# A change to a kernel

A Trainium2 kernel in raw Bass. Each change is traced through the code before it is run; then its result is given, and at the end why.

## The inputs

From the reference program:

~~~python
kernel_name = 'mk_seq_preln_d2_jaxref_r8_4417a1'
~~~

The reference program's inputs, by name, type and shape:

~~~text
L0_attn_x: float32 [2, 1024, 128]
L0_attn_ln1_g: float32 [2, 128]
L0_attn_ln1_b: float32 [2, 128]
L0_attn_ln2_g: float32 [2, 128]
L0_attn_ln2_b: float32 [2, 128]
L0_attn_wq: float32 [2, 128, 128]
L0_attn_bq: float32 [2, 128]
L0_attn_wk: float32 [2, 128, 128]
L0_attn_bk: float32 [2, 128]
L0_attn_wv: float32 [2, 128, 128]
L0_attn_bv: float32 [2, 128]
L0_attn_wo: float32 [2, 128, 128]
L0_attn_w1: float32 [2, 128, 512]
L0_attn_b1: float32 [2, 512]
L0_attn_w2: float32 [2, 512, 128]
L0_ffn_wqkv: float32 [2, 128, 1536]
L0_ffn_q_scale: float32 [2, 64]
L0_ffn_k_scale: float32 [2, 64]
L0_ffn_wo: float32 [2, 512, 128]
L0_ffn_ln_g: float32 [2, 128]
L0_ffn_ln_b: float32 [2, 128]
L0_ffn_w1: float32 [2, 128, 682]
L0_ffn_b1: float32 [2, 682]
L0_ffn_w2: float32 [2, 341, 128]
L0_ffn_b2: float32 [2, 128]
L1_attn_qkv_w: float32 [128, 384]
L1_attn_qkv_b: float32 [384]
L1_attn_rq_w: float32 [128, 32]
L1_attn_rq_b: float32 [32]
L1_attn_rkv_w: float32 [128, 64]
L1_attn_rkv_b: float32 [64]
L1_attn_rout_w: float32 [32, 128]
L1_attn_rout_b: float32 [128]
L1_attn_out_w: float32 [128, 128]
L1_attn_out_b: float32 [128]
L1_attn_gl_w: float32 [8, 1]
L1_attn_gr_w: float32 [8, 1]
L1_ffn_Wr: float32 [128, 64]
L1_ffn_br: float32 [64]
L1_ffn_Wup: float32 [64, 128, 32]
L1_ffn_bup: float32 [64, 32]
L1_ffn_Wgate: float32 [64, 128, 32]
L1_ffn_bgate: float32 [64, 32]
L1_ffn_Wdown: float32 [64, 32, 128]
L1_ffn_bdown: float32 [64, 128]
~~~

## The kernel

This version passes the check below. Parts that the changes do not touch are left out, as marked.

~~~python
from contextlib import ExitStack
import numpy as np
import concourse.bass as bass
from concourse import mybir
P = 128
T = 2048
SEQ = 1024
NB = T // SEQ
NT = T // P
TPS = SEQ // P
CH = 512
NCH = T // CH
LAYERS = 2
EPS = 1e-5
NEG = -1e30
FFN_HID = int(P * 4 * 2 / 3)
FFN_BLOCKS = [(0, 128), (128, 128), (256, FFN_HID - 256)]
LAT = 64
POOL = SEQ // LAT
# ... lines 20 to 26 left out
BROAD = 192
# ... lines 28 to 30 left out
U16 = mybir.dt.uint16
ALU = mybir.AluOpType
ACT = mybir.ActivationFunctionType
AX = mybir.AxisListType.X
ds = bass.ds
def build(nc, a, out):
    ctx = ExitStack()
    with ctx, nc.allow_non_contiguous_dma(reason="biases as columns, one element per partition"):
        def sb(name, shape, dt=F32, stack=ctx):
            return stack.enter_context(nc.sbuf_tensor(name, shape, dt))
        groups = {}
        def sems(phase, names, stack=ctx):
            if (phase, stack) not in groups:
                groups[phase, stack] = [stack.enter_context(nc.semaphore(f"{phase}_{n}")) for n in names.split()]
            return groups[phase, stack]
# ... lines 46 to 52 left out
        def chain(eng, sem, base=0):
            count = [0]
            def step(ins):
                count[0] += 1
                ins.then_inc(sem, 1)
                eng.wait_ge(sem, base + count[0])
            return step
        psb = ctx.enter_context(nc.psum_tensor("psb", [P, 8, CH], F32))
        X = sb("X", [P, T])
        H = sb("H", [P, T])
        XL = sb("XL", [P, T])
        ident = sb("ident", [P, P])
        identb = sb("identb", [P, P], BF16)
# ... lines 66 to 68 left out
        bank = [psb[:, i, :] for i in range(8)]
        def cs(c):
            return slice(c * CH, (c + 1) * CH)
        loaded, turned, kept, made = sems("start", "loaded turned kept made")
# ... lines 73 to 76 left out
                def _(sp):
                    sp.dma_start(ident[:], a["c_ident"]).then_inc(loaded, 16)
                    sp.dma_start(xtok[:], a["L0_attn_x"].rearrange("b (n p) d -> p (b n) d", p=P)).then_inc(loaded, 16)
# ... lines 80 to 93 left out
                def _(pe):
                    pe.wait_ge(loaded, 32)
                    for c in range(NCH):
                        for j in range(4):
                            last = pe.transpose(psb[:, c, j * P:(j + 1) * P], xtok[:, 4 * c + j, :], ident[:])
                        last.then_inc(turned, 1)
# ... lines 100 to 116 left out
                        def _(sp):
                            total[0] = loads(sp, loaded)
                            sp.wait_ge(loaded, total[0])
# ... lines 120 to 181 left out
                def _(pe):
                    for c in range(NCH):
                        for j, w in enumerate(weights):
                            last = pe.matmul(bank[c], w, sources[j][:, cs(c)], start=(j == 0), stop=(j == len(weights) - 1))
                        last.then_inc(summed, 1)
                @block.vector
                def _(dve):
                    for c in range(NCH):
                        dve.wait_ge(summed, c + 1)
                        dve.tensor_tensor(dst[:, cs(c)], dst[:, cs(c)], bank[c], ALU.add).then_inc(added, 1)
            clear(g)
        def full_attention(tag, Q, KH, KL, V, scale, result, bias):
            KB = SEQ // P
            units = [(n, h) for n in range(NT) for h in range(2)]
            NU = len(units)
            NP = 4
# ... lines 198 to 212 left out
                    def _(pool):
                        for u in range(NU):
                            p = pr[:, u % NP, :]
                            pool.wait_ge(exped, u + 1)
                            pool.wait_ge(inverted, u + 1)
                            pool.tensor_tensor(p, p, rs[:, u % 2:u % 2 + 1].broadcast_to([P, SEQ]), ALU.mult).then_inc(scaled, 1)
# ... lines 219 to 317 left out
        def window_attention(tag, Q, K, V, VS, masks, prs, pt, scale):
            HW = SEQ // 2 // 64
            groups = [(b, half, j) for b in range(NB) for half in range(2) for j in range(4)]
            NG = len(groups)
            NP = len(prs)
            g = (scored, maxed, negated, exped, inverted, scaled, turned, kept_a, kept_v, mixed, normed) = sems(
                "windows", "scored maxed negated exped inverted scaled turned kept_a kept_v mixed normed")
            with ExitStack() as st:
# ... lines 326 to 334 left out
                with nc.Block() as block:
                    @block.gpsimd
                    def _(pool):
                        for n in range(NG):
                            p = prs[n % NP]
                            pool.wait_ge(inverted, n + 1)
                            pool.wait_ge(exped, n + 1)
                            pool.tensor_tensor(p, p, rs[:, n % 2, :].unsqueeze(2).broadcast_to([P, HW, P]), ALU.mult).then_inc(scaled, 1)
                    @block.tensor
                    def _(pe):
                        def scores(n):
# ... lines 346 to 354 left out
                            for k in range(HW // 2):
                                for odd in range(2):
                                    for h in range(2):
# ... lines 358 to 360 left out
                                        last = pe.matmul(psb[64 * odd:64 * odd + 64, 2 * (n % 2) + h, k * P:(k + 1) * P], Q[r, j, q:q + 64],
                                                         K[r, j, o:o + P], start=False, stop=True, tile_position=(64 * h, 64 * odd),
                                                         skip_group_check=True)
# ... lines 364 to 372 left out
                        def mix(n):
                            b, half, j = groups[n]
# ... lines 375 to 456 left out
        def local_maxima(tag, Q, KM, masks, ends, first, MT):
            NG = 2 * NT
            g = scored, maxed, split, turned, moved, cleared = sems("maxima", "scored maxed split turned moved cleared")
            with ExitStack() as st:
                mx = sb(f"{tag}_mx", [P, NT, 4, 4], stack=st)
                parts = sb(f"{tag}_parts", [P, 2, 4, 8, 4], BF16, stack=st)
                rest = sb(f"{tag}_rest", [P, 2, 4, 4], stack=st)
                def sview(k):
# ... lines 465 to 468 left out
                with nc.Block() as block:
                    @block.tensor
                    def _(pe):
# ... lines 472 to 480 left out
                        def scores(k):
                            n, half = divmod(k, 2)
# ... lines 483 to 493 left out
                            for c in range(4):
                                for j in range(4):
                                    r = slice(32 * j, 32 * j + 32)
                                    x = t * P + 32 * c
                                    last = pe.matmul(sview(k)[32 * c:32 * c + 32, j, :, :], Q[r, n * P + 32 * c:n * P + 32 * c + 32],
                                                     KM[r, 2 * half:2 * half + 2, b, x:x + WIDE], start=False, stop=True,
                                                     tile_position=(32 * j, 32 * c), skip_group_check=True)
# ... lines 501 to 518 left out
                    def _(dve):
# ... lines 520 to 523 left out
                        for k in range(NG):
                            n, half = divmod(k, 2)
# ... lines 526 to 532 left out
                    def _(pool):
                        pool.memset(parts[:], 0.0).then_inc(cleared, 1)
                        pool.wait_ge(cleared, 1)
                        for n in range(NT):
                            step = chain(pool, split, 5 * n)
                            pool.wait_ge(maxed, 2 * n + 2)
                            if n >= 2:
                                pool.wait_ge(turned, n - 1)
# ... lines 541 to 547 left out
        def local_attention(tag, K, QM, VM, MT, masks, minus, ident2, halves, scale, result, bias, own, total):
            NG = 2 * NT
            NP = 3
            g = scored, exped, mixed, cleared, added, swapped, biased, inverted, normed = sems(
                "local", "scored exped mixed cleared added swapped biased inverted normed")
            with ExitStack() as st:
                pt = sb(f"{tag}_pt", [P, NP, 4, 2, BROAD], stack=st)
                sums = sb(f"{tag}_sums", [P, 2, P], stack=st)
                sview = psb[:, 0:4, 0:2 * BROAD].rearrange("p j (u x) -> p j u x", u=2)
                def vview(n, c):
                    return psb[:, 4 + 2 * (n % 2) + c, 0:2 * BROAD].rearrange("p (v x) -> p v x", v=2)
                with nc.Block() as block:
                    @block.gpsimd
                    def _(pool):
                        pool.memset(own, 0.0)
                        pool.memset(total, 0.0).then_inc(cleared, 1)
                    @block.tensor
                    def _(pe):
                        def scores(k, side):
                            n, half = divmod(k, 2)
                            b, t = divmod(n, TPS)
                            if k:
                                pe.wait_ge(exped, 2 * k - 1 + side)
                            for e in range(2):
                                for c in range(2):
                                    for j in (2 * side, 2 * side + 1):
                                        r = slice(32 * j, 32 * j + 32)
                                        o = sview[64 * c:64 * c + 64, j, :, :].rearrange("p u (e x) -> p u e x", x=64)[:, :, 0:3:2, :]
                                        pe.matmul(o, ident2[r, e, :], masks[r, e, :, :].unsqueeze(1).broadcast_to([32, 2, 2, 64]),
                                                  start=(e == 0), stop=False, tile_position=(32 * j, 64 * c), skip_group_check=True)
                            for u in range(2):
                                for c in range(2):
                                    for j in (2 * side, 2 * side + 1):
                                        r = slice(32 * j, 32 * j + 32)
                                        q = t * P + 64 * c
                                        pe.matmul(sview[64 * c:64 * c + 64, j, u, :], minus[r, 2 * half + u, :], MT[r, b, q:q + BROAD], start=False, stop=False,
                                                  tile_position=(32 * j, 64 * c), skip_group_check=True)
                            for c in range(2):
                                for j in (2 * side, 2 * side + 1):
                                    r = slice(32 * j, 32 * j + 32)
                                    q = n * P + 64 * c
                                    last = pe.matmul(sview[64 * c:64 * c + 64, j, :, :], K[r, q:q + 64], QM[r, 2 * half:2 * half + 2, q:q + BROAD],
                                                     start=False, stop=True, tile_position=(32 * j, 64 * c), skip_group_check=True)
                            last.then_inc(scored, 1)
                        def mix(k):
                            n, half = divmod(k, 2)
                            pe.wait_ge(exped, 2 * k + 2)
                            if n >= 2 and half == 0:
                                pe.wait_ge(added, 8 * (n - 1))
                            for u in range(2):
                                h = 2 * half + u
                                for c in range(2):
                                    for j in range(4):
                                        r = slice(64 * c, 64 * c + 64)
                                        last = pe.matmul(vview(n, c)[32 * j:32 * j + 32, half, :], VM[r, n, h * P + 32 * j:h * P + 32 * j + 32],
                                                         pt[r, k % NP, j, u, :], start=(h == 0), stop=(h == 3), tile_position=(64 * c, 32 * j),
                                                         skip_group_check=True)
                            last.then_inc(mixed, 1)
# ... lines 606 to 613 left out
                    def _(act):
                        for k in range(NG):
                            for side in range(2):
                                two = slice(2 * side, 2 * side + 2)
                                act.wait_ge(scored, 2 * k + side + 1)
                                if k >= NP:
                                    act.wait_ge(mixed, k - NP + 1)
                                act.activation(pt[:, k % NP, two, :, :], sview[:, two, :, :], ACT.Exp, scale=scale).then_inc(exped, 1)
                    @block.vector
                    def _(dve):
                        dve.wait_ge(cleared, 1)
                        for n in range(NT):
                            dve.wait_ge(mixed, 2 * n + 2)
# ... lines 627 to 644 left out
        HEADS, DH = 2, 64
        layer_norm("n0", X, H)
        with ExitStack() as st:
# ... lines 648 to 656 left out
            with nc.Fori(0, LAYERS) as l:
                def row(name, l=l):
                    return a[name][ds(l, 1), :]
                def loads(sp, sem, l=l):
                    parts = [(rot[:], a["c_rot"])]
# ... lines 662 to 675 left out
                with ExitStack() as sa:
# ... lines 677 to 684 left out
                    with ExitStack() as sc, nc.Block() as block:
# ... lines 686 to 703 left out
                        def _(dve):
                            def rest(n):
# ... lines 706 to 725 left out
                        def _(pool):
                            for n in range(2 * NCH):
                                c, h = divmod(n, 2)
                                pool.wait_ge(k_upper, n + 1)
                                pool.tensor_tensor(KL[:, h, cs(c)], kf[:, h, :], KH[:, h, cs(c)], ALU.subtract).then_inc(k_rest, 1)
# ... lines 731 to 747 left out
                with ExitStack() as sa, nc.Block() as block:
# ... lines 749 to 766 left out
                    def _(act):
                        act.wait_ge(scaled, 1)
                        for u in range(4 * NCH):
                            act.wait_ge(hid_rdy, u + 1)
                            if u >= 2:
                                act.wait_ge(hid_out, u - 1)
                            act.activation(sg[:, u % 2, :], bank[u % 4], ACT.Sigmoid, bias=bhs[:, u % 4:u % 4 + 1],
                                           scale=1.702).then_inc(sig_rdy, 1)
# ... lines 775 to 790 left out
        HEADS, DH = 8, 64
        HD = HEADS * DH
        with ExitStack() as st:
# ... lines 794 to 802 left out
            mask = sb("F_mask", [P, 2, CH], BF16, stack=st)
            def row(name, l):
# ... lines 805 to 810 left out
            def ffn_weights(l):
                parts = [(w1[:], a["L0_ffn_w1"][ds(l, 1)].rearrange("a p n -> (a p) n")),
# ... lines 813 to 828 left out
            with nc.Fori(0, LAYERS) as l:
# ... lines 830 to 847 left out
                        def _(sp, l=l):
                            issue(sp, loaded, ffn_weights(l))
                            for n in range(NT):
                                sp.wait_ge(v_kept, n + 1)
                                if n + 1 < NT:
                                    sp.dma_start(VS[0:HALF, n + 1, :, :], V[HALF:P, n, :, :]).then_inc(v_moved, 16)
                                sp.dma_start(VS[HALF:P, n, :, :], V[0:HALF, n, :, :]).then_inc(v_moved, 16)
                            sp.wait_ge(loaded, 16 * FFN_LOADS)
                            sp.wait_ge(v_moved, 16 * (2 * NT - 1))
# ... lines 857 to 987 left out
                with ExitStack() as sa, nc.Block() as block:
# ... lines 989 to 993 left out
                    def _(pe):
# ... lines 995 to 999 left out
                        for u in range(NU):
# ... lines 1001 to 1004 left out
                            pe.matmul(psb[0:m, 2 * (u % 2), :], w1[:, FFN_HID + o:FFN_HID + o + m], XL[:, cs(c)], start=True, stop=True).then_inc(g_rdy, 1)
                            pe.matmul(psb[0:m, 2 * (u % 2) + 1, :], w1[:, o:o + m], XL[:, cs(c)], start=True, stop=True).then_inc(a_rdy, 1)
# ... lines 1007 to 1010 left out
                    def _(act):
                        for u in range(NU):
                            j = u % NJ
                            m = FFN_BLOCKS[j][1]
                            act.wait_ge(g_rdy, u + 1)
                            if u >= 2:
                                act.wait_ge(hid_out, u - 1)
                            act.activation(gl[0:m, u % 2, :], psb[0:m, 2 * (u % 2), :], ACT.Gelu, bias=bag[0:m, 3 + j:4 + j]).then_inc(gelu_rdy, 1)
# ... lines 1019 to 1033 left out
                            if u > NJ and u % NJ == 1:
                                add(u // NJ - 1)
                        add(NCH - 1)
                clear(g)
        HEADS, DH = 16, 8
        LH = 4
        LD = LH * DH
        with ExitStack() as st:
# ... lines 1042 to 1070 stand in the diff
                for d, s in parts:
                    sp.dma_start(d, s).then_inc(sem, 16)
                return 16 * len(parts)
            layer_norm("n5", X, XL, loads=loads, add=H)
            with ExitStack() as sa:
                QN = sb("G_Q", [P, T], stack=sa)
                KN = sb("G_KN", [P, T], stack=sa)
                QM = sb("G_QM", [P, 4, T + P], stack=sa)
                KM = sb("G_K", [P, 4, NB, P + SEQ], stack=sa)
# ... lines 1080 to 1087 stand in the diff
                        sp.dma_start(bits[:].bitcast(U16), a["c_bits"]).then_inc(loaded, 16)
                        sp.wait_ge(loaded, 16)
                    @block.tensor
                    def _(pe):
                        for c in range(NCH):
                            o = 4 * (c % 2)
                            for i, out_ in enumerate((q_out, k_out)):
                                if c >= 2:
                                    pe.wait_ge(out_, c - 1)
                                pe.matmul(bank[o + i], wqkv[:, i * P:(i + 1) * P], XL[:, cs(c)], start=True, stop=True).then_inc(qk_rdy, 1)
                            if c >= 2:
                                pe.wait_ge(v_out, 4 * (c - 1))
                            for j in range(4):
# ... lines 1101 to 1109 stand in the diff
                            b, x = divmod(c * CH, SEQ)
                            dve.wait_ge(k_out, c + 1)
                            for h in range(4):
                                dve.tensor_scalar(KM[:, h, b, P + x:P + x + CH], KN[:, cs(c)], rows[:, h:h + 1], None, ALU.mult)
                            for h in range(2, 4):
                                last = dve.tensor_scalar(QM[:, h, cs(c)], QN[:, cs(c)], rows[:, h:h + 1], None, ALU.mult)
                            last.then_inc(masked, 1)
                            if c == 0:
                                dve.tensor_scalar(GL[:], same[:], gl[:, 0:1], None, ALU.mult)
                                dve.tensor_scalar(GR[:], same[:], gr[:, 0:1], None, ALU.mult)
                    @block.gpsimd
                    def _(pool):
                        for c in range(NCH):
                            pool.memset(VM[:, 4 * c:4 * c + 4, :], 0.0).then_inc(zeroed, 1)
                        for c in range(NCH):
                            pool.wait_ge(q_out, c + 1)
                            pool.tensor_tensor(QM[:, 0:2, cs(c)], QN[:, cs(c)].unsqueeze(1).broadcast_to([P, 2, CH]),
                                               rows[:, 0:2].unsqueeze(2).broadcast_to([P, 2, CH]), ALU.mult)
                        pool.wait_ge(zeroed, NCH)
# ... lines 1129 to 1135 left out
                    def _(act):
                        for c in range(NCH):
                            o = 4 * (c % 2)
                            act.wait_ge(qk_rdy, 2 * c + 1)
                            act.activation(QN[:, cs(c)], bank[o], ACT.Identity, bias=bqkv[:, 0:1]).then_inc(q_out, 1)
                            act.wait_ge(qk_rdy, 2 * c + 2)
                            act.activation(KN[:, cs(c)], bank[o + 1], ACT.Identity, bias=bqkv[:, 1:2]).then_inc(k_out, 1)
                            act.wait_ge(v_rdy, c + 1)
                            act.wait_ge(zeroed, c + 1)
# ... lines 1145 to 1152 stand in the diff
                local_maxima("G2", QN, KM, bits[:, 0:64].rearrange("p (e n) -> p e n", e=2),
                             lambda v: v.rearrange("p u (e x) -> p u e x", x=32)[:, :, 0:5:4, :],
                             bits[:, at[1]:at[2]].rearrange("p (c x) -> p c x", c=4), MT)
# ... lines 1156 to 1267 stand in the diff
                R = sb("G_R", [P, T], stack=sa)
                gt = sb("G_gt", [P, T], stack=sa)
                D = sb("G_D", [P, T], stack=sa)
# ... lines 1271 to 1277 stand in the diff
                        pe.matmul(bank[4 + c], GR[:], R[:, cs(c)], start=False, stop=True).then_inc(gate_rdy, 1)
                    for c in range(NCH):
                        pe.wait_ge(mixd, c + 1)
                        pe.matmul(bank[c], wout[:], D[:, cs(c)], start=True, stop=True).then_inc(out_rdy, 1)
                @block.vector
                def _(dve):
                    for c in range(NCH):
                        dve.wait_ge(rem_rdy, c + 1)
                        dve.tensor_scalar(R[:, cs(c)], bank[c], brout[:, 0:1], None, ALU.add).then_inc(rem, 1)
                    dve.wait_ge(rem, NCH)
                    for c in range(NCH):
                        dve.tensor_tensor(D[:, cs(c)], LT[:, cs(c)], R[:, cs(c)], ALU.subtract).then_inc(diff, 1)
# ... lines 1290 to 1301 left out
                def _(act):
                    for c in range(NCH):
                        act.wait_ge(gate_rdy, c + 1)
                        act.activation(gt[:, cs(c)], bank[4 + c], ACT.Sigmoid).then_inc(gate, 1)
# ... lines 1306 to 1592 left out
                def _(sp):
                    with sp.Fori(1, PAIRS) as i:
                        for o in range(2):
                            sp.wait_ge(down_n, (2 * i + o - 1) * NCH)
                            issue(sp, load[o], down_weights(2 * i + o, o))
# ... lines 1598 to 1653 left out
        with ExitStack() as st, nc.Block() as block:
            xtok = sb("ytok", [P, NT, P], stack=st)
            @block.tensor
            def _(pe):
                for c in range(NCH):
                    for j in range(4):
                        n = 4 * c + j
                        last = pe.transpose(psb[:, c, j * P:(j + 1) * P], X[:, n * P:(n + 1) * P], ident[:])
                    last.then_inc(turned, 1)
            @block.vector
            def _(dve):
                for c in range(NCH):
                    dve.wait_ge(turned, c + 1)
                    dve.tensor_copy(xtok[:, 4 * c:4 * c + 4, :], bank[c].rearrange("p (j n) -> p j n", n=P)).then_inc(kept, 1)
            @block.sync
            def _(sp):
                o = out.rearrange("b (n p) d -> p (b n) d", p=P)
                for c in range(NCH):
                    sp.wait_ge(kept, c + 1)
                    sp.dma_start(o[:, 4 * c:4 * c + 4, :], xtok[:, 4 * c:4 * c + 4, :]).then_inc(stored, 16)
                sp.wait_ge(stored, 16 * NCH)
def constants():
# ... lines 1676 to 1684 left out
    half = np.arange(0, 64, 2).astype(f)
    inv = (f(1.0) / (f(10000.0) ** (half / f(64)))).astype(f)
# ... lines 1687 to 1703 left out
    x = np.arange(WIDE)[None, :]
    ends = np.r_[0:32, P:WIDE]
    own = (x >= i) & (x < P + i)
    row = np.arange(P)[:, None]
    parts = [np.where(own[:, ends], f(0), f(NEG))]
    parts += [np.where(own & (x >= P - 32 * b), f(0), f(NEG)) for b in range(4)]
    x = np.r_[0:64, P:BROAD][None, :]
    parts += [np.where((x > i + 32 * e) & (x <= P + i + 32 * e), f(0), f(NEG)) for e in range(2)]
    parts += [np.where((row % 32 < 12) & (row % 4 == h), f(-1), f(0)).repeat(64, 1) for h in range(4)]
# ... lines 1713 to 1722 stand in the diff
    c["c_ranks"] = np.tile(np.arange(1, NGRP + 1).astype(f), (E, 1))
    return {k: np.ascontiguousarray(v) for k, v in c.items()}
_INS = ['L0_attn_x', 'L0_attn_ln1_g', 'L0_attn_ln1_b', 'L0_attn_ln2_g', 'L0_attn_ln2_b', 'L0_attn_wq', 'L0_attn_bq', 'L0_attn_wk',
        'L0_attn_bk', 'L0_attn_wv', 'L0_attn_bv', 'L0_attn_wo', 'L0_attn_w1', 'L0_attn_b1', 'L0_attn_w2', 'L0_ffn_wqkv',
        'L0_ffn_q_scale', 'L0_ffn_k_scale', 'L0_ffn_wo', 'L0_ffn_ln_g', 'L0_ffn_ln_b', 'L0_ffn_w1', 'L0_ffn_b1', 'L0_ffn_w2',
        'L0_ffn_b2', 'L1_attn_qkv_w', 'L1_attn_qkv_b', 'L1_attn_rq_w', 'L1_attn_rq_b', 'L1_attn_rkv_w', 'L1_attn_rkv_b',
        'L1_attn_rout_w', 'L1_attn_rout_b', 'L1_attn_out_w', 'L1_attn_out_b', 'L1_attn_gl_w', 'L1_attn_gr_w', 'L1_ffn_Wr',
        'L1_ffn_br', 'L1_ffn_Wup', 'L1_ffn_bup', 'L1_ffn_Wgate', 'L1_ffn_bgate', 'L1_ffn_Wdown', 'L1_ffn_bdown']
# ... lines 1731 to 1747 left out
~~~

## The check

Each version is built for the chip and then run in the instruction-level simulator with its race detector on. The run must end, and the outputs must be finite and agree with the reference within bounds. A version can fail by a data race, a semaphore race, a deadlock, NaN or inf, wrong values, a read of memory that it has not written, or a refusal by the build. The simulator fills memory that was never written with NaN and refuses most reads of bytes that still belong to an earlier tile. The race detector takes semaphore waits and drains, with what follows from them, as order. Queue order serves between TensorE's matmuls and transposes, except in the row-tile case below; on another engine it does not order a compute instruction's write after an earlier compute instruction's read, whatever the distance. It also counts as data races, when nothing orders them, two engines on one PSUM bank and 32-partition quadrant, reads included; two matmuls from different row tiles of one tiling mode into one bank and quadrant; and two Pool instructions in which different Q7 cores both read or both write the same 16 partitions, the cores being counted from each operand's start partition. A wait on an engine's compute instruction covers its earlier compute instructions. Most reads of SBUF or PSUM bytes last written under another tensor's name are refused, padding included.

## Change 1, to the kernel above

~~~diff
--- before.py
+++ after.py
@@ -1042,29 +1042,29 @@
             wqkv = sb("G_wqkv", [P, 3 * P], stack=st)
             wrq = sb("G_wrq", [P, LD], stack=st)
             wrkv = sb("G_wrkv", [P, 2 * LD], stack=st)
-            wrout = sb("G_wrout", [LD, P], stack=st)
+            wrout = sb("G_wrout", [P, P], stack=st)
             wout = sb("G_wout", [P, P], stack=st)
             bqkv = sb("G_bqkv", [P, 3], stack=st)
-            brq = sb("G_brq", [LD, 1], stack=st)
-            brkv = sb("G_brkv", [LD, 2], stack=st)
+            brq = sb("G_brq", [P, 1], stack=st)
+            brkv = sb("G_brkv", [P, 2], stack=st)
             brout, bout, gl, gr = (sb(f"G_c{n}", [P, 1], stack=st) for n in range(4))
-            hm = sb("G_hm", [P, HEADS], stack=st)
             rows = sb("G_rows", [P, 6], stack=st)
             same = sb("G_same", [P, P], stack=st)
             GL = sb("G_GL", [P, P], stack=st)
             GR = sb("G_GR", [P, P], stack=st)
             LT = sb("G_LT", [P, T], stack=st)
-            total = sb("G_LO", [P, T], stack=st)
-            LO = total[0:LD, :]
-            RQ = sb("G_RQ", [LD, T], stack=st)
+            total = sb("G_total", [P, T], stack=st)
+            LO = sb("G_LO4", [P, CH], stack=st)
             def loads(sp, sem):
                 parts = [(wqkv[:], a["L1_attn_qkv_w"]), (wrq[:], a["L1_attn_rq_w"]), (wrkv[:], a["L1_attn_rkv_w"]),
-                         (wrout[:], a["L1_attn_rout_w"]), (wout[:], a["L1_attn_out_w"]), (hm[:], a["c_heads"]), (rows[:], a["c_rows"]), (same[:], a["c_same"]),
+                         (wout[:], a["L1_attn_out_w"]), (rows[:], a["c_rows"]), (same[:], a["c_same"]),
                          (bqkv[:], a["L1_attn_qkv_b"].rearrange("(j p) -> p j", p=P)),
-                         (brq[:], a["L1_attn_rq_b"].rearrange("(p o) -> p o", o=1)),
-                         (brkv[:], a["L1_attn_rkv_b"].rearrange("(j p) -> p j", p=LD)),
                          (brout[:], a["L1_attn_rout_b"].rearrange("(p o) -> p o", o=1)),
                          (bout[:], a["L1_attn_out_b"].rearrange("(p o) -> p o", o=1))]
+                for c in range(NCH):
+                    r = slice(LD * c, LD * c + LD)
+                    parts += [(wrout[r, :], a["L1_attn_rout_w"]), (brq[r, :], a["L1_attn_rq_b"].rearrange("(p o) -> p o", o=1)),
+                              (brkv[r, :], a["L1_attn_rkv_b"].rearrange("(j p) -> p j", p=LD))]
                 for t, n in ((gl, "gl_w"), (gr, "gr_w")):
                     for h in range(HEADS):
                         parts.append((t[h * DH:(h + 1) * DH, :], a[f"L1_attn_{n}"]))
@@ -1080,8 +1080,8 @@
                 VM = sb("G_V", [P, NT, 4 * (P + DH)], stack=sa)
                 MT = sb("G_MT", [P, NB, SEQ + P], BF16, stack=sa)
                 bits = sb("G_bits", [P, 64 + 4 * WIDE + 256 + 256 + 128], BF16, stack=sa)
-                g = loaded, qk_rdy, q_out, k_out, v_rdy, v_out, rq_rdy, rq_out, zeroed, masked = sems(
-                    "G1", "loaded qk_rdy q_out k_out v_rdy v_out rq_rdy rq_out zeroed masked", st)
+                g = loaded, qk_rdy, q_out, k_out, v_rdy, v_out, zeroed, masked = sems(
+                    "G1", "loaded qk_rdy q_out k_out v_rdy v_out zeroed masked", st)
                 with nc.Block() as block:
                     @block.sync
                     def _(sp):
@@ -1101,9 +1101,6 @@
                                 last = pe.matmul(psb[:, o + 3, j * P:(j + 1) * P], XL[:, (4 * c + j) * P:(4 * c + j + 1) * P],
                                                  wqkv[:, 2 * P:3 * P], start=True, stop=True)
                             last.then_inc(v_rdy, 1)
-                            if c >= 2:
-                                pe.wait_ge(rq_out, c - 1)
-                            pe.matmul(psb[0:LD, o + 2, :], wrq[:], XL[:, cs(c)], start=True, stop=True).then_inc(rq_rdy, 1)
                     @block.vector
                     def _(dve):
                         for c in range(NCH):
@@ -1145,8 +1142,6 @@
                             for j in range(4):
                                 own = VM[:, 4 * c + j, :].rearrange("p (h n) -> p h n", h=4)[:, :, 0:P].rearrange("p h (q n) -> p h q n", q=4)[:, :, :, 0:DH]
                                 act.activation(own, psb[:, o + 3, j * P:(j + 1) * P].rearrange("p (q h d) -> p h q d", q=4, h=4), ACT.Copy).then_inc(v_out, 1)
-                            act.wait_ge(rq_rdy, c + 1)
-                            act.activation(RQ[:, cs(c)], psb[0:LD, o + 2, :], ACT.Identity, bias=brq[:, 0:1]).then_inc(rq_out, 1)
                 clear(g)
                 at = [0, 64, 64 + 4 * WIDE]
                 at += [at[2] + 256, at[2] + 512]
@@ -1156,112 +1151,143 @@
                 ident2 = bits[:, at[4]:at[4] + 128].rearrange("p (e n) -> p e n", e=2)
                 local_attention("G2", KN, QM, VM, MT, bits[:, at[2]:at[3]].rearrange("p (v e n) -> p v e n", v=2, e=2),
                                 bits[:, at[3]:at[4]].rearrange("p (h n) -> p h n", h=4), ident2, rows[:, 4:6], DH ** -0.5, LT, bqkv[:, 2:3], H[:], total[:])
-            g = (loaded, dstep, pooled, proj, keyed, valued, scored, shifted, exped, turned, kept, mixed, normed, back) = sems(
-                "G3", "loaded dstep pooled proj keyed valued scored shifted exped turned kept mixed normed back", st)
+            g = (loaded, pooled, rq_rdy, proj, rq_out, keyed, valued, scored, maxed, split, turned, moved, rescored, exped, mixed,
+                 inverted, normed, emptied) = sems(
+                "G3", "loaded pooled rq_rdy proj rq_out keyed valued scored maxed split turned moved rescored exped mixed "
+                "inverted normed emptied", st)
             with ExitStack() as sa, nc.Block() as block:
-                mraw = sb("G_lraw", [P, TPS * LH * LAT], stack=sa)
-                mask = sb("G_lmask", [P, TPS * LH * LAT], BF16, stack=sa)
+                lbits = sb("G_lbits", [P, P + TPS * 2 * LAT + 2 * P], BF16, stack=sa)
+                own = sb("G_lown", [P, 2, LD], stack=sa)
                 pool_t = sb("G_pool", [P, NB, 2, LAT], stack=sa)
-                rk = sb("G_rk", [LD, NB * LAT], stack=sa)
-                rkz = sb("G_rkz", [LD, NB, LH, LAT], stack=sa)
-                rvz = sb("G_rvz", [P, NB, 2, 2 * DH], stack=sa)
-                sh = sb("G_lsh", [P, TPS, LH, LAT], stack=sa)
-                pr = sb("G_lpr", [P, TPS, LH, LAT], stack=sa)
-                pt = sb("G_lpt", [P, 2 * TPS, P], stack=sa)
-                mx = sb("G_lmx", [P, TPS * LH], stack=sa)
-                sm = sb("G_lsm", [P, TPS * LH], stack=sa)
-                on = sb("G_lon", [P, TPS, LD], stack=sa)
-                sview = psb[:, 0:4, :].rearrange("p a (t n) -> p (a t) n", t=2).rearrange("p t (h n) -> p (t h) n", h=LH)
+                rq = sb("G_rq", [P, CH], stack=sa)
+                rk = sb("G_rk", [P, NB * LAT], stack=sa)
+                rkz = sb("G_rkz", [P, NB, LH, LAT], stack=sa)
+                rvz = sb("G_rvz", [P, NB, 2, LD], stack=sa)
+                mx = sb("G_lmx", [P, NT, LH], stack=sa)
+                parts = sb("G_lparts", [P, NT, 8, LH], BF16, stack=sa)
+                rest = sb("G_lrest", [P, 2, NT, LH], stack=sa)
+                mt = sb("G_lmt", [P, CH], BF16, stack=sa)
+                pr = sb("G_lpr", [P, 2, T], stack=sa)
+                inv = sb("G_linv", [P, CH], stack=sa)
+                group = lbits[:, 0:P]
+                lmask = lbits[:, P:P + TPS * 2 * LAT].rearrange("p (t h l) -> p t h l", t=TPS, h=2)
+                minus = lbits[:, P + TPS * 2 * LAT:3 * P + TPS * 2 * LAT].rearrange("p (o n) -> p o n", o=2)
                 @block.sync
                 def _(sp):
-                    sp.dma_start(mraw[:], a["c_latent"]).then_inc(loaded, 16)
+                    sp.dma_start(lbits[:].bitcast(U16), a["c_lbits"]).then_inc(loaded, 16)
+                    sp.dma_start(own[:], a["c_lown"].rearrange("p (o n) -> p o n", o=2)).then_inc(loaded, 16)
+                @block.gpsimd
+                def _(pool):
+                    pool.memset(parts[:], 0.0).then_inc(emptied, 1)
                 @block.vector
                 def _(dve):
-                    step = chain(dve, dstep)
+                    step = chain(dve, pooled)
                     y = XL[:, :].rearrange("p (b l o) -> p b l o", b=NB, o=POOL)
                     step(dve.tensor_reduce(pool_t[:, :, 0, :], y, AX, ALU.add))
                     step(dve.tensor_scalar(pool_t[:, :, 0, :], pool_t[:, :, 0, :], 1.0 / POOL, None, ALU.mult))
                     dve.tensor_copy(pool_t[:, :, 1, :], pool_t[:, :, 0, :]).then_inc(pooled, 1)
-                    step(dve.memset(rvz[:], 0.0))
-                    dve.wait_ge(loaded, 16)
-                    dve.tensor_copy(mask[:], mraw[:]).then_inc(keyed, 1)
                     dve.wait_ge(proj, 1)
-                    step(dve.tensor_scalar(rk[:], psb[0:LD, 4, 0:NB * LAT], brkv[:, 0:1], None, ALU.add))
-                    dve.tensor_tensor(rkz[:, :, :, :], rk[:, :].rearrange("p (b l) -> p b l", b=NB).unsqueeze(2).broadcast_to([LD, NB, LH, LAT]),
-                                      hm[0:LD, 0:LH].unsqueeze(1).unsqueeze(3).broadcast_to([LD, NB, LH, LAT]), ALU.mult).then_inc(keyed, 1)
-                    for o in range(2):
-                        r = slice(o * LAT, (o + 1) * LAT)
-                        v = psb[r, 5, 0:NB * LD].rearrange("p (b a o d) -> p b a o d", b=NB, a=2, d=DH)[:, :, :, o, :]
-                        dve.tensor_copy(rvz[r, :, :, o * DH:(o + 1) * DH], v).then_inc(valued, 1)
+                    dve.tensor_scalar(rk[:], psb[:, 5, 0:NB * LAT], brkv[:, 0:1], None, ALU.add).then_inc(keyed, 1)
+                    dve.wait_ge(keyed, 1)
+                    dve.tensor_tensor(rkz[:, :, :, :], rk[:, :].rearrange("p (b l) -> p b l", b=NB).unsqueeze(2).broadcast_to([P, NB, LH, LAT]),
+                                      rows[:, 0:LH].unsqueeze(1).unsqueeze(3).broadcast_to([P, NB, LH, LAT]), ALU.mult).then_inc(keyed, 1)
+                    dve.wait_ge(loaded, 32)
+                    dve.wait_ge(proj, 2)
+                    dve.tensor_tensor(rvz[:, :, :, :], psb[:, 6, 0:NB * LD].rearrange("p (b n) -> p b n", b=NB).unsqueeze(2).broadcast_to([P, NB, 2, LD]),
+                                      own[:, :, :].unsqueeze(1).broadcast_to([P, NB, 2, LD]), ALU.mult).then_inc(valued, 1)
+                    for i in range(2):
+                        dve.wait_ge(scored, i + 1)
+                        dve.tensor_reduce(mx[:, :, :].rearrange("p (c i) h -> p c (i h)", c=4)[:, :, 8 * i:8 * i + 8],
+                                          psb[:, 4 * i:4 * i + 4, :].rearrange("p c (g l) -> p c g l", l=LAT), AX, ALU.max).then_inc(maxed, 1)
+                    dve.wait_ge(maxed, 2)
+                    dve.wait_ge(emptied, 1)
+                    step = chain(dve, split)
+                    step(dve.tensor_copy(parts[:, :, 0, :], mx[:]))
+                    step(dve.tensor_tensor(rest[:, 0, :, :], mx[:], parts[:, :, 0, :], ALU.subtract))
+                    step(dve.tensor_copy(parts[:, :, 1, :], rest[:, 0, :, :]))
+                    step(dve.tensor_tensor(rest[:, 1, :, :], rest[:, 0, :, :], parts[:, :, 1, :], ALU.subtract))
+                    dve.tensor_copy(parts[:, :, 2, :], rest[:, 1, :, :]).then_inc(split, 1)
+                    dve.wait_ge(turned, 1)
+                    dve.tensor_copy(mt[:], bank[0]).then_inc(moved, 1)
                     for b in range(NB):
-                        dve.wait_ge(scored, b + 1)
-                        step(dve.tensor_reduce(mx[:], sview, AX, ALU.max))
-                        dve.tensor_tensor(sh[:, :, :, :].rearrange("p t h n -> p (t h) n"), sview,
-                                          mx[:].unsqueeze(2).broadcast_to([P, TPS * LH, LAT]), ALU.subtract).then_inc(shifted, 1)
-                        dve.wait_ge(exped, b + 1)
-                        step(dve.tensor_reduce(sm[:], pr[:, :, :, :].rearrange("p t h n -> p (t h) n"), AX, ALU.add))
-                        step(dve.reciprocal(sm[:], sm[:]))
-                        for i in range(4):
-                            dve.wait_ge(turned, 4 * b + i + 1)
-                            dve.tensor_copy(pt[:, 4 * i:4 * i + 4, :], bank[4 + i % 2].rearrange("p (j n) -> p j n", n=P)).then_inc(kept, 1)
-                        dve.wait_ge(mixed, b + 1)
-                        dve.tensor_tensor(on[:, :, :].rearrange("p t (h d) -> p (t h) d", d=DH),
-                                          psb[:, 6, 0:TPS * LD].rearrange("p (g d) -> p g d", d=DH),
-                                          sm[:].unsqueeze(2).broadcast_to([P, TPS * LH, DH]), ALU.mult).then_inc(normed, 1)
-                        dve.wait_ge(back, b + 1)
-                        for i in range(2):
-                            o = b * SEQ + i * CH
-                            step(dve.tensor_scalar(LO[:, o:o + CH], psb[0:LD, (7, 4)[i], :], brkv[:, 1:2], None, ALU.add))
-                        dve.memset(LO[:, b * SEQ:b * SEQ + POOL], 0.0)
-                        step(dve.memset(LT[:, b * SEQ:b * SEQ + 1], 0.0))
+                        dve.memset(LT[:, b * SEQ:b * SEQ + 1], 0.0)
+                    dve.wait_ge(mixed, 1)
+                    dve.reciprocal(inv[:], bank[1]).then_inc(inverted, 1)
+                    dve.wait_ge(inverted, 1)
+                    dve.tensor_tensor(LO[:], bank[0], inv[:], ALU.mult).then_inc(normed, 1)
+                    dve.wait_ge(normed, 1)
+                    dve.tensor_scalar(LO[:], LO[:], brkv[:, 1:2], None, ALU.add).then_inc(normed, 1)
+                    dve.wait_ge(normed, 2)
+                    for c in (0, 2):
+                        dve.memset(LO[LD * c:LD * c + LD, 0:POOL], 0.0)
                 @block.tensor
                 def _(pe):
-                    pe.wait_ge(pooled, 1)
-                    pv = pool_t[:, :, :, :]
+                    def lane(c):
+                        return slice(LD * c, LD * c + LD)
+                    for c in range(NCH):
+                        last = pe.matmul(psb[lane(c), 4, :], wrq[:], XL[:, cs(c)], start=True, stop=True, tile_position=(0, LD * c), skip_group_check=True)
+                    last.then_inc(rq_rdy, 1)
+                    pe.wait_ge(pooled, 3)
+                    for c in range(NCH):
+                        last = pe.matmul(psb[lane(c), 5, 0:NB * LAT].rearrange("p (b l) -> p b l", b=NB), wrkv[:, 0:LD], pool_t[:, :, 0, :], start=True, stop=True,
+                                         tile_position=(0, LD * c), skip_group_check=True)
+                    last.then_inc(proj, 1)
                     for b in range(NB):
-                        pe.matmul(psb[0:LD, 4, b * LAT:(b + 1) * LAT], wrkv[:, 0:LD], pv[:, b, 0, :], start=True, stop=True)
-                        last = pe.matmul(psb[:, 5, b * LD:(b + 1) * LD], pv[:, b, :, :].rearrange("p o l -> p (o l)"), wrkv[:, LD:2 * LD],
-                                         start=True, stop=True)
+                        last = pe.matmul(psb[:, 6, b * LD:(b + 1) * LD], pool_t[:, b, :, :].rearrange("p o l -> p (o l)"), wrkv[:, LD:2 * LD],
+                                         start=True, stop=True, skip_group_check=True)
                     last.then_inc(proj, 1)
+                    pe.wait_ge(rq_out, 1)
                     pe.wait_ge(keyed, 2)
-                    for b in range(NB):
-                        if b:
-                            pe.wait_ge(shifted, b)
-                        for t in range(TPS):
-                            o = psb[:, t // 2, (t % 2) * LH * LAT:(t % 2 + 1) * LH * LAT]
-                            pe.matmul(o, identb[:], mask[:, t * LH * LAT:(t + 1) * LH * LAT], start=True, stop=False)
-                            last = pe.matmul(o, RQ[:, (b * TPS + t) * P:(b * TPS + t + 1) * P], rkz[:, b, :, :].rearrange("p h l -> p (h l)"),
-                                             start=False, stop=True)
-                        last.then_inc(scored, 1)
-                        pe.wait_ge(exped, b + 1)
-                        pe.wait_ge(valued, 2)
+                    pe.wait_ge(loaded, 32)
+                    pe.wait_ge(valued, 1)
+                    for i in range(4):
+                        for c in range(NCH):
+                            r = lane(c)
+                            pe.matmul(psb[:, 4 * (i // 2) + c, (i % 2) * 256:(i % 2) * 256 + 256].rearrange("p (h l) -> p h l", h=LH), group[r, :],
+                                      lmask[r, 4 * (c % 2) + i, 0:1, :].broadcast_to([LD, LH, LAT]), start=(i % 2 == 0), stop=False,
+                                      tile_position=(LD * c, 0), skip_group_check=True)
+                        for c in range(NCH):
+                            r = lane(c)
+                            last = pe.matmul(psb[:, 4 * (i // 2) + c, (i % 2) * 256:(i % 2) * 256 + 256], rq[r, i * P:(i + 1) * P],
+                                             rkz[r, c // 2, :, :].rearrange("p h l -> p (h l)"), start=False, stop=True,
+                                             tile_position=(LD * c, 0), skip_group_check=True)
+                        if i % 2:
+                            last.then_inc(scored, 1)
+                    pe.wait_ge(split, 5)
+                    for i in range(4):
+                        for c in range(NCH):
+                            last = pe.matmul(psb[lane(c), 0, i * P:(i + 1) * P], parts[:, 4 * c + i, :, :].rearrange("p s h -> p (s h)"), identb[:],
+                                             start=True, stop=True, tile_position=(0, LD * c), skip_group_check=True)
+                    last.then_inc(turned, 1)
+                    pe.wait_ge(moved, 1)
+                    for o in range(2):
                         for i in range(4):
-                            if i >= 2:
-                                pe.wait_ge(kept, 4 * b + i - 1)
-                            elif b:
-                                pe.wait_ge(kept, 4 * b)
-                            for j in range(4):
-                                t, h = divmod(4 * i + j, 2)
-                                last = pe.transpose(psb[:, 4 + i % 2, j * P:(j + 1) * P],
-                                                    pr[:, t, 2 * h:2 * h + 2, :].rearrange("p h n -> p (h n)"), ident[:])
-                            last.then_inc(turned, 1)
-                        pe.wait_ge(kept, 4 * b + 4)
-                        for j in range(2 * TPS):
-                            last = pe.matmul(psb[:, 6, j * 2 * DH:(j + 1) * 2 * DH], pt[:, j, :], rvz[:, b, j % 2, :], start=True, stop=True)
-                        last.then_inc(mixed, 1)
-                        pe.wait_ge(normed, b + 1)
-                        for t in range(TPS):
-                            last = pe.transpose(psb[0:LD, (7, 4)[t // 4], (t % 4) * P:(t % 4 + 1) * P], on[:, t, :], ident[:])
-                        last.then_inc(back, 1)
+                            for c in range(NCH):
+                                r = lane(c)
+                                pe.matmul(psb[:, 4 * o + c, i * P:(i + 1) * P], lmask[r, 4 * (c % 2) + i, :, :].rearrange("p h l -> p (h l)"), group[r, :],
+                                          start=(i == 0), stop=False, tile_position=(LD * c, 0), skip_group_check=True)
+                        for c in range(NCH):
+                            pe.matmul(bank[4 * o + c], minus[lane(c), o, :], mt[lane(c), :], start=False, stop=False,
+                                      tile_position=(LD * c, 0), skip_group_check=True)
+                        for c in range(NCH):
+                            last = pe.matmul(bank[4 * o + c], rkz[lane(c), c // 2, 2 * o:2 * o + 2, :].rearrange("p h l -> p (h l)"), rq[lane(c), :],
+                                             start=False, stop=True, tile_position=(LD * c, 0), skip_group_check=True)
+                        last.then_inc(rescored, 1)
+                    for o in range(2):
+                        pe.wait_ge(exped, o + 1)
+                        for i in range(2):
+                            for c in range(NCH):
+                                w = own[:, o, :] if i else rvz[:, c // 2, o, :]
+                                last = pe.matmul(psb[lane(c), i, :], w, pr[:, o, cs(c)], start=(o == 0), stop=(o == 1),
+                                                 tile_position=(0, LD * c), skip_group_check=True)
+                    last.then_inc(mixed, 1)
                 @block.scalar
                 def _(act):
-                    for b in range(NB):
-                        act.wait_ge(shifted, b + 1)
-                        if b:
-                            act.wait_ge(turned, 4 * b)
-                            act.wait_ge(normed, b)
-                        act.activation(pr[:, :, :, :].rearrange("p t h n -> p (t h n)"), sh[:, :, :, :].rearrange("p t h n -> p (t h n)"),
-                                       ACT.Exp, scale=DH ** -0.5).then_inc(exped, 1)
+                    act.wait_ge(rq_rdy, 1)
+                    act.activation(rq[:], bank[4], ACT.Identity, bias=brq[:, 0:1]).then_inc(rq_out, 1)
+                    for o in range(2):
+                        act.wait_ge(rescored, o + 1)
+                        act.activation(pr[:, o, :], psb[:, 4 * o:4 * o + 4, :].rearrange("p c n -> p (c n)"), ACT.Exp, scale=DH ** -0.5).then_inc(exped, 1)
             clear(g)
             g = rem_rdy, rem, gate_rdy, gate, diff, prod, mixd, out_rdy, added = sems("G4", "rem_rdy rem gate_rdy gate diff prod mixd out_rdy added", st)
             with ExitStack() as sa, nc.Block() as block:
@@ -1271,7 +1297,8 @@
                 @block.tensor
                 def _(pe):
                     for c in range(NCH):
-                        pe.matmul(bank[c], wrout[:], LO[:, cs(c)], start=True, stop=True).then_inc(rem_rdy, 1)
+                        r = slice(LD * c, LD * c + LD)
+                        pe.matmul(bank[c], wrout[r, :], LO[r, :], start=True, stop=True, tile_position=(LD * c, 0), skip_group_check=True).then_inc(rem_rdy, 1)
                     for c in range(NCH):
                         pe.wait_ge(rem, c + 1)
                         pe.matmul(bank[4 + c], GL[:], LT[:, cs(c)], start=True, stop=False)
@@ -1713,10 +1740,13 @@
     parts += [(np.arange(64)[None, :] == i + 32 * e).astype(f) for e in range(2)]
     c["c_bits"] = (np.concatenate(parts, 1).astype(f).view(np.uint32) >> 16).astype(np.uint16)
     c["c_rows"] = np.concatenate([row % 32 // 8 == np.arange(4)[None, :], row % 32 // 16 == np.arange(2)[None, :]], 1).astype(f)
-    q = (np.arange(TPS)[None, :] * P + np.arange(P)[:, None]) // POOL
-    m = np.arange(LAT)[None, None, :] < q[:, :, None]
-    c["c_latent"] = np.where(m, f(0), f(NEG)).astype(f)[:, :, None, :].repeat(4, 2).reshape(P, TPS * 4 * LAT)
-    c["c_heads"] = (np.arange(P)[:, None] // 8 == np.arange(16)[None, :]).astype(f)
+    g = row % 32
+    parts = [((np.arange(P)[None, :] // POOL == g) & (g < 8)).astype(f)]
+    l = np.arange(LAT)[None, :]
+    parts += [np.where((g < 8) & (l >= 8 * t + g), f(NEG), f(0)) for t in range(TPS) for _ in range(2)]
+    parts += [np.where((g < 12) & (g % 4 == 2 * o + np.arange(P)[None, :] // LAT), f(-1), f(0)) for o in range(2)]
+    c["c_lbits"] = (np.concatenate(parts, 1).astype(f).view(np.uint32) >> 16).astype(np.uint16)
+    c["c_lown"] = np.concatenate([np.arange(32)[None, :] // 8 == 2 * o + row // LAT for o in range(2)], 1).astype(f)
     c["c_same"] = (np.arange(P)[:, None] // 8 == np.arange(P)[None, :] // 8).astype(f)
     c["c_select"] = np.tile((np.arange(E)[:, None] == np.arange(E * EH)[None, :] // EH).astype(f), (2, 1))
     c["c_before"] = (np.arange(P)[:, None] < np.arange(P)[None, :]).astype(f)
~~~

### Trace

1. Hunks in order.
 - Weights: `wrout`, `brq`, `brkv` grow to 128 partitions. `hm` and `RQ` go. `total` becomes "G_total" and `LO` a new [P, CH] tile "G_LO4". `loads` copies three weights once per 32-partition lane.
 - G1: the `rq` matmul into bank o+2, its ACT copy and the semaphores `rq_rdy`, `rq_out` go.
 - G3: the whole latent attention is rewritten on banks 0-7 with 18 semaphores.
 - G4: the first matmul takes K=32 lanes of `wrout` and `LO`.
 - Constants: `c_latent` and `c_heads` go; `c_lbits` and `c_lown` come.

2. Does `loads` fill every lane? r = 0:32, 32:64, 64:96, 96:128 receives `wrout`, `brq`, and `brkv` through `"(j p) -> p j", p=LD`, which is [32, 2]. The parts are 9 + 12 + 32 = 53, and `return 16 * len(parts)` follows that number. All rows are written under their own names before use.

3. Does removing the G1 pair leave a wait behind? Every printed use of `rq_rdy` and `rq_out` in G1 leaves with its producer, and the tuple shrinks with them. Bank o+2 is then idle there. `RQ` and `hm` have no printed reader left. `c_heads` could be read in lines left out, which cannot be seen.

4. Constants. The `c_lbits` width is 128 + 8·2·64 + 2·128 = 1408, equal to `P + TPS * 2 * LAT + 2 * P`. `group` has a 1 at token//16 == g with g < 8, so each token meets exactly one row. `lmask` is NEG where l >= 8t+g, the complement of the old `l < q` with q = 8t+g. `minus` has -1 at rows g < 12 with g % 4 == 2o + column//64. `c_lown` is [128, 64], split into o=2 by 32. The shapes and meanings agree.

5. First PE work: four matmuls to `psb[lane(c), 4, :]` at tile (0, 32c), each M=32 into its own quadrant, then `rq_rdy`. ACT reads bank 4 while PE goes on to banks 5 and 6, so there is no shared bank. PE waits `pooled` at 3: the DVE chain gives 1 and 2, each waited, and the copy to slot 1 gives 3. The value is right and covers both slots of `pool_t`. Bank 6 receives two b groups, each with start=True. The second clears bits, not data, as the Trainium skill's PSUM page states, and nothing accumulates there.

6. DVE waits `proj` 1, reads bank 5 and makes `rk`; it waits `keyed` 1 and makes `rkz` with `rows[:, 0:LH]`, which is row%32//8 == h, right for each lane. Then `loaded` 32 and `proj` 2 precede `rvz`. That instruction has one PSUM input and one SBUF input, with shapes [P, 2, 2, 32]. Both operands of the `rkz` product start at partition 0.

7. Scores. i=0: lane c goes to bank c, columns 0:256, `start=True`; then the rq·rkz product accumulates. i=1: columns 256:512, start False, bits cleared by i=0, so the mask overwrites and the product adds. i=2, 3 use banks 4-7. Could they hit unread data? `rq_out` 1, `keyed` 2 and `valued` 1 stand before the loop and cover the reads of banks 4, 5 and 6. Do row tiles share a bank? Bank 4(i//2)+c has only row tile c, so no.

8. Maxima. `scored` rises after i=1 and i=3. DVE reduces banks 0-3 while PE writes 4-7: disjoint. Input [P, 4, 8, 64] gives `mx` slots c·16 + 8i..+8, that is subtiles 2i, 2i+1 by four heads, matching `mx[:, 4c+i, h]`.

9. Split. `emptied` orders the Pool memset before the DVE copies. Four chained steps and one increment make `split` 5, which PE awaits. The subtractions give three bf16 pieces. For a fully masked row the maximum is the truncated bf16 NEG itself, so the first piece is exact and the rests are 0.

10. Transposition. `parts[:, 4c+i]` [128, 32] against `identb` writes `psb[lane(c), 0, i*P..]`. Bank 0's earlier scores are ordered: their reduction precedes `split` 5. Repeated starts at i=1..3 clear bits only, and the data stays. DVE copies bank 0 to `mt`, and PE waits `moved` before writing bank 0 again. All 128 partitions × 512 columns are written.

11. Rescoring, o=0: mask matmuls for i=0..3 per lane, start only at i=0, the others overwriting fresh columns; then `minus`·`mt`, then `rkz`·`rq`, all start False on set bits. Lane c keeps to row tile c and bank 4o+c. Order of sums: NEG, plus 1e30 exactly 0 for masked rows, then the score, so exp stays finite. Elsewhere NEG remains and exp gives 0. At o=1, banks 4-7 were reduced before `split`, while ACT reads banks 0-3. No collision.

12. Mixing. o=0 waits `exped` 1, so banks 0 and 1 have been read; ACT may be on 4-7. For i=0, 1 and c=0..3, start=True per quadrant; o=1 waits `exped` 2 and accumulates. `pr[:, o, cs(c)]` matches ACT's (c n) order. `mixed` lets DVE read bank 1, then bank 0. The sum is nonzero in every row, since the maximum's own term is exp(0) before rounding, or 64 ordinary terms in masked rows.

13. `LO`: the product, the bias and the memset are separated by `normed` 1 and 2. The memset for c = 0 and 2 zeroes tokens 0:16 of each batch, at start partitions 0 and 64. `LT`'s first columns are zeroed before the block ends, with no reader inside it. Waits by engine: DVE before `scored` needs only proj, loaded and its own steps; PE before its scores needs pooled, rq_out, keyed, loaded and valued, each obtainable. No cycle appears.

14. G4: `wrout[r, :]` and `LO[r, :]` share lane r and go to bank c with tile (32c, 0). Could `rem_rdy` increments from different row tiles swap? The Trainium skill's TensorE page says MATMULs start and complete in program order, concurrent tiles included. Each row tile has its own bank.

15. Space: persistent tiles lose RQ's 8 KiB and gain 2 KiB. The G3 local tiles total about 30 KiB against about 40 KiB before. Semaphores grow by two net. Operand dtypes pair up: bf16 with bf16, fp32 with fp32.

16. Weighing: no fault was found. The riskiest new access is the reuse of bank 0 across scores, transposition, rescoring and mixing under differing tile shapes, closed by `pe.wait_ge(split, 5)`, `pe.wait_ge(moved, 1)` and `pe.wait_ge(exped, o + 1)`. What remains is the unseen declaration of the constants and other users of `c_heads`. The version is expected to pass.

Verdict before the run: it passes the check (chance of passing: 84 in 100).

### Result

The version produced NaN or inf.

~~~text
NonfiniteError: dt.float32@psb_set:[[4096, 128], [1, 2048]]_acted has 178 nonfinite elements, 0.067901611328125%
~~~

## Trying a fix

The message names 128 partitions by 2048 elements of `psb`, whose partition step is 4096: four banks, the shape ACT's `Exp` reads after `rescored`. It counts 178 nonfinite elements. For tokens 0 to 15 of each batch, 8t+g is 0, so `l >= 8 * t + g` masks all 64 latents. The maximum is then NEG; subtracting it cancels the mask, and the raw score is added with no shift. Nothing bounds it: above about 251, `exp(score * 8 ** -0.5)` overflows. The old order rounded NEG plus score to NEG first, giving exp(0). A repair must make these rows' shift their own score maximum. Leaving that group unmasked in `c_lbits` does so for both passes, and `LO[..., 0:POOL]` is zeroed anyway.

~~~diff
--- before.py
+++ after.py
@@ -1744,5 +1744,5 @@
     parts = [((np.arange(P)[None, :] // POOL == g) & (g < 8)).astype(f)]
     l = np.arange(LAT)[None, :]
-    parts += [np.where((g < 8) & (l >= 8 * t + g), f(NEG), f(0)) for t in range(TPS) for _ in range(2)]
+    parts += [np.where((g < 8) & (l >= 8 * t + g) & (8 * t + g > 0), f(NEG), f(0)) for t in range(TPS) for _ in range(2)]
     parts += [np.where((g < 12) & (g % 4 == 2 * o + np.arange(P)[None, :] // LAT), f(-1), f(0)) for o in range(2)]
     c["c_lbits"] = (np.concatenate(parts, 1).astype(f).view(np.uint32) >> 16).astype(np.uint16)
~~~

Every row now keeps at least one unmasked latent, so its maximum is a real score, each exponent is at most about zero, and the sum contains a term near 1. The shape stays [128, 64], and no wait, space or instruction changes. The first 16 tokens get different unused averages, which the memsets for c = 0 and 2 replace by zero. Later steps had not yet run, so a hidden fault in mixing or G4 remains the main risk. Chance of passing: 88 in 100.

The patched version passed the check.

The pass supports the unshifted exponentials as the source of the nonfinite values. The patch alters the exponents of tokens 0 to 15 of each batch alone, so on the same inputs all 178 lay in their columns. The patched version was not run on a chip. The patch cures the fault for the check. It gives up the mask on the first group, whose averages the `LO` memsets overwrite, as they did before the patch. "A repair must make these rows' shift their own score maximum" is too strong: adding `rkz`·`rq` before `minus`·`mt` would give exp(0).

## Why change 1 failed

The rule is fp32 arithmetic in the code: NEG plus a score of ordinary size rounds to NEG, so the maximum of a fully masked row holds no score. Subtracting it bounds the exponent if the score was rounded into NEG first; the new order cancels NEG first and adds the score to 0. Before the change `sview` already held mask plus score when `mx` was reduced and subtracted, so `sh` was 0 throughout a fully masked row.

A chip's final output should survive (not run): each token keeps its own column through mixing, and `dve.memset(LO[LD * c:LD * c + LD, 0:POOL], 0.0)` for c in (0, 2) overwrites precisely those columns.

On a chip. Only the checker objects to this; by the code and the pages no harm to the result on a chip follows (not run).

The trace in hindsight. Step 11 went wrong: "NEG, plus 1e30 exactly 0 for masked rows, then the score, so exp stays finite". It derived the unshifted score correctly, then assumed without any bound that its exponential was finite. `rq` and `rkz` are projections through `wrq` and `wrkv`, multiplied over 8 dimensions. Comparing the removed order of operations with the new one would have shown that the safeguard was lost.

Step 12 repeats the error with "64 ordinary terms in masked rows". Step 13 noted the memset of tokens 0:16 but did not connect it with those rows; it protects the output, not the intermediate finiteness check. Step 16 ranked bank reuse as the riskiest place and left the numerical range out. The counts in steps 2, 4 and 15 (53 parts, 1408 columns, two more semaphores, about 30 KiB) hold.

To carry over. When a masked softmax is rebuilt as a PSUM sum, follow a fully masked row in the exact order of addition: the score must be added before NEG and the maximum cancel, or the row must be left unmasked; otherwise the score reaches exp unshifted, which is safe only where it is bounded. A later overwrite of those rows does not keep the intermediate finite.
